# A change to a kernel

A Trainium2 kernel in Tile. Each change is traced through the code before it is run; then its result is given, and at the end why.

## The inputs

From the reference program:

~~~python
kernel_name = 'mk_xattn_ffn_d4_seqx_r8_e49e8a'
~~~

The reference program's inputs, by name, type and shape:

~~~text
x: float32 [8, 128, 128]
ctx_1024: float32 [8, 77, 128]
mask_Bx1xSxS2_if1: int32 [8, 1, 128, 77]
L0_xattn_w_q: float32 [128, 128]
L0_xattn_b_q: float32 [128]
L0_xattn_w_k: float32 [128, 128]
L0_xattn_b_k: float32 [128]
L0_xattn_w_v: float32 [128, 128]
L0_xattn_b_v: float32 [128]
L0_xattn_w_o: float32 [128, 128]
L0_xattn_b_o: float32 [128]
L0_ffn_gamma_x: float32 [128]
L0_ffn_gamma_slot: float32 [128]
L0_ffn_slot_embeds: float32 [8, 64, 128]
L0_ffn_w1: float32 [128, 512]
L0_ffn_w2: float32 [512, 128]
L1_xattn_ln_gamma: float32 [128]
L1_xattn_ln_beta: float32 [128]
L1_xattn_w_q: float32 [128, 1024]
L1_xattn_w_kv: float32 [128, 2048]
L1_xattn_w_out: float32 [1024, 128]
L1_xattn_b_out: float32 [128]
L1_xattn_gate: float32 [1]
L1_ffn_gate_w: float32 [128, 64]
L1_ffn_gate_b: float32 [64]
L1_ffn_w1: float32 [64, 128, 512]
L1_ffn_b1: float32 [64, 512]
L1_ffn_w2: float32 [64, 512, 128]
L1_ffn_b2: float32 [64, 128]
L2_xattn_Wq: float32 [128, 128]
L2_xattn_bq: float32 [128]
L2_xattn_Wk: float32 [128, 128]
L2_xattn_bk: float32 [128]
L2_xattn_Wv: float32 [128, 128]
L2_xattn_bv: float32 [128]
L2_xattn_Wo: float32 [128, 128]
L2_xattn_bo: float32 [128]
L2_xattn_g1: float32 [128]
L2_xattn_b1: float32 [128]
L2_xattn_W1: float32 [128, 512]
L2_xattn_bf1: float32 [512]
L2_xattn_W2: float32 [512, 128]
L2_xattn_bf2: float32 [128]
L2_xattn_g2: float32 [128]
L2_xattn_b2: float32 [128]
L2_ffn_Wqkv: float32 [6, 128, 3072]
L2_ffn_q_scale: float32 [6, 64]
L2_ffn_k_scale: float32 [6, 64]
L2_ffn_Wo: float32 [6, 1024, 128]
L2_ffn_ln_g: float32 [6, 128]
L2_ffn_ln_b: float32 [6, 128]
L2_ffn_W1: float32 [6, 128, 682]
L2_ffn_b1: float32 [6, 682]
L2_ffn_W2: float32 [6, 341, 128]
L2_ffn_b2: float32 [6, 128]
L3_xattn_ln_scale: float32 [128]
L3_xattn_ln_bias: float32 [128]
L3_xattn_Wq: float32 [128, 512]
L3_xattn_Wkv: float32 [128, 1024]
L3_xattn_Wo: float32 [512, 128]
L3_ffn_wqkv: float32 [2, 128, 1536]
L3_ffn_q_scale: float32 [2, 64]
L3_ffn_k_scale: float32 [2, 64]
L3_ffn_wo: float32 [2, 512, 128]
L3_ffn_ln_g: float32 [2, 128]
L3_ffn_ln_b: float32 [2, 128]
L3_ffn_w1: float32 [2, 128, 682]
L3_ffn_b1: float32 [2, 682]
L3_ffn_w2: float32 [2, 341, 128]
L3_ffn_b2: float32 [2, 128]
~~~

## The kernel

This version passes the check below. Parts that the changes do not touch are left out, as marked.

~~~python
# ... lines 1 to 4 stand in the diff
from concourse import mybir
from concourse.masks import make_identity
from concourse._compat import with_exitstack
F32 = mybir.dt.float32
BF16 = mybir.dt.bfloat16
I32 = mybir.dt.int32
U32 = mybir.dt.uint32
AF = mybir.ActivationFunctionType
ALU = mybir.AluOpType
AX = mybir.AxisListType
PSUM = bass.MemoryType.PSUM
DRAM = bass.MemoryType.DRAM
P = 128
B = 8
# ... lines 19 to 25 stand in the diff
        self.at, self.parts, self.n = {}, [], 0
    def add(self, name, a):
        a = np.asarray(a)
        a = a.reshape(a.shape[0], -1)
        self.at[name] = (self.n, a.shape[1])
        self.n += a.shape[1]
        self.parts.append(a)
    def array(self):
        return np.ascontiguousarray(np.concatenate(self.parts, axis=1))
def chunked(w):
    return w.reshape(-1, P, w.shape[-1]).transpose(1, 0, 2).reshape(P, -1)
def padded_rows(w, rows):
    out = np.zeros((rows,) + w.shape[1:], w.dtype)
    out[: w.shape[0]] = w
    return out
def gated_bias(b):
    return padded_rows_halves(b).reshape(6, P).T
def padded_rows_halves(b):
# ... lines 44 to 50 stand in the diff
    t = np.arange(P, dtype=np.float32)
    fr = t[:, None] * inv[None, :]
    fr = np.concatenate([fr, fr], -1)
    base = (half + np.float32(0.4 * 64)) / np.float32(1.4 * 64)
    power = (t - P // 2) / np.float32(window // 2)
    sc = base[None, :] ** power[:, None]
    sc = np.concatenate([sc, sc], -1)
    sign = np.where(np.arange(64) < 32, -1.0, 1.0).astype(np.float32)
    cos, sin = np.cos(fr), np.sin(fr) * sign
    return np.stack([8 * cos * sc, 8 * sin * sc, cos / sc, sin / sc], 1).astype(np.float32)
def shape_constants():
    c = Pack()
    p = np.arange(P)
    f = np.float32
    c.add("tri", (p[:, None] < p[None, :]).astype(f))
    c.add("shift", (p[:, None] == p[None, :] - 1).astype(f))
# ... lines 67 to 72 stand in the diff
    c.add("heads", (p[:, None] // 8 == np.arange(16)[None, :]).astype(f))
    inv = np.float32(1.0) / np.float32(10000.0) ** (np.arange(0, 8, 2, dtype=f) / np.float32(8))
    fr = np.repeat(p[:, None].astype(f) * inv[None, :], 2, axis=1)
    cos, sin = np.cos(fr), np.sin(fr) * np.tile(np.array([-1.0, 1.0], f), 4)
    s = f(1.0 / np.sqrt(8.0))
    c.add("rope", np.stack([cos * s, sin * s, cos, sin], 1).astype(f))
    c.add("xpos32", rotary_constants(32))
    c.add("xpos64", rotary_constants(64))
    return c
def laid_out(i):
    i = {k: np.asarray(v) for k, v in i.items()}
    cst = shape_constants()
    row = Pack()
# ... lines 86 to 92 stand in the diff
                 "L1_xattn_ln_gamma", "L1_xattn_ln_beta", "L3_xattn_ln_scale", "L3_xattn_ln_bias"):
        col.add(name, i[name].reshape(P, 1))
    col.add("L2_xattn_bf1", i["L2_xattn_bf1"].reshape(4, P).T)
    for m in ("L2_ffn", "L3_ffn"):
        col.add(m + "_ln_g", i[m + "_ln_g"].T)
        col.add(m + "_ln_b", i[m + "_ln_b"].T)
        col.add(m + "_b1", np.concatenate([gated_bias(b) for b in i[m + "_b1"]], 1))
    col.add("L1_ffn_b1", i["L1_ffn_b1"].reshape(NE, 4, P).transpose(2, 0, 1))
# ... lines 101 to 103 left out
    w0.add("L0_slots", chunked(i["L0_ffn_slot_embeds"].reshape(512, P)))
    w0.add("L0_w1", i["L0_ffn_w1"])
    w0.add("L0_w2", chunked(i["L0_ffn_w2"]))
    w1 = Pack()
    w1.add("L1_q", i["L1_xattn_w_q"])
    w1.add("L1_kv", i["L1_xattn_w_kv"])
    w1.add("L1_o", chunked(i["L1_xattn_w_out"]))
    w = Pack()
    w.add("L1_gate", i["L1_ffn_gate_w"])
    for name in ("Wq", "Wk", "Wv", "Wo", "W1"):
        w.add("L2_" + name, i["L2_xattn_" + name])
    w.add("L2_W2", chunked(i["L2_xattn_W2"]))
    w.add("L3_q", i["L3_xattn_Wq"])
# ... lines 117 to 124 stand in the diff
    experts = np.concatenate(
        [i["L1_ffn_w1"], i["L1_ffn_w2"].reshape(NE, 4, P, P).transpose(0, 2, 1, 3).reshape(NE, P, 512)], 2)
    arrays = {
        "x": i["x"], "mask": i["mask_Bx1xSxS2_if1"].reshape(B, P, KC),
        "ctxT": np.ascontiguousarray(i["ctx_1024"].reshape(B * KC, P).T),
        "cst": cst.array(), "row": row.array(), "col": col.array(), "w0": w0.array(), "w1": w1.array(),
        "w": w.array(),
        "experts": np.ascontiguousarray(experts), "expert_b2": i["L1_ffn_b2"],
        "l2a": l2a, "l2b": l2b, "l3a": l3a, "l3b": l3b,
    }
    return arrays, {"cst": cst.at, "row": row.at, "col": col.at, "w0": w0.at, "w1": w1.at, "w": w.at}
class Chip:
    def __init__(self, ctx, tc, a, at, early):
        self.tc, self.nc, self.a, self.at = tc, tc.nc, a, at
# ... lines 139 to 145 stand in the diff
        for h in range(2):
            nc.sync.dma_start(self.x[:, 4 * h : 4 * h + 4, :],
                              a["x"][4 * h : 4 * h + 4].rearrange("b s d -> s b d"))
        self.pack("col", self.keep)
        self.pack("w0", early)
        self.ctxT = self.keep.tile([P, B * KC], F32, name="ctxT_sb")
        nc.sync.dma_start(self.ctxT, a["ctxT"])
        self.pack("row", self.keep)
        self.pack("cst", self.keep)
        self.pack("w1", early)
        self.pack("w", self.keep)
        self.ident = self.keep.tile([P, P], F32, name="ident")
        make_identity(nc, self.ident)
        self.identb = self.keep.tile([P, P], BF16, name="identb")
        nc.vector.tensor_copy(self.identb, self.ident)
        self.ones = self.keep.tile([P, P], F32, name="ones")
        nc.gpsimd.memset(self.ones, 1.0)
        self.mhalf = self.keep.tile([P, 32], F32, name="mhalf")
        nc.gpsimd.memset(self.mhalf, -0.5)
    def pack(self, name, pool):
        src = self.a[name]
        t = pool.tile([P, src.shape[1]], F32, name="p_" + name)
        self.nc.sync.dma_start(t, src if src.shape[0] == P else src.to_broadcast([P, src.shape[1]]))
        self.packs[name] = t
# ... lines 170 to 177 stand in the diff
        self.turn ^= 1
        if self.turn:
            self.nc.vector.tensor_copy(out, in_)
        else:
            self.nc.scalar.copy(out, in_)
    def inv_root(self, out, v, n, least=None):
        nc = self.nc
        t = self.tiny.tile([P, n], F32, tag="var", name="var")
        if least is None:
            nc.gpsimd.tensor_scalar(t, v, EPS, None, ALU.add)
        else:
            nc.gpsimd.tensor_scalar(t, v, least, None, ALU.max)
        nc.gpsimd.tensor_tensor(out, t, self.mhalf[:, :n], ALU.pow)
    def normed(self, outs, ins):
        nc, n = self.nc, len(ins)
        mv = self.tiny.tile([P, n, 2], F32, tag="mv", name="mv")
        rstd = self.tiny.tile([P, n], F32, tag="rstd", name="rstd")
        for j, v in enumerate(ins):
            st = self.tiny.tile([P, 6], F32, tag="st", name="st")
            nc.vector.bn_stats(st, v)
            nc.vector.bn_aggr(mv[:, j, :], st)
        self.inv_root(rstd, mv[:, :, 1], n)
        for j, v in enumerate(ins):
            nc.vector.tensor_scalar(outs[j], v, mv[:, j, 0:1], rstd[:, j : j + 1], ALU.subtract, ALU.mult)
    def turned(self, ins, parts=P):
# ... lines 203 to 206 left out
    def x_half(self, h):
        return [self.x[:, 4 * h + j, :] for j in range(4)]
def spread(ap, n, at):
    ap = ap.unsqueeze(at)
    shape = list(ap.shape)
    shape[at] = n
    return ap.to_broadcast(shape)
def attend(c, pool, sc, nk, v, nh, av, by_head):
    nc = c.nc
    nm = c.tiny.tile([P, nh], F32, tag="nm", name="nm")
    nc.vector.tensor_reduce(nm, sc, AX.X, ALU.max, negate=True)
    pr = pool.tile([P, nh, nk], F32, tag="pr", name="pr", bufs=3)
# ... lines 219 to 224 left out
    tp = c.turned([pr[:, j, :] for j in range(nh)], nk)
# ... lines 226 to 239 left out
def attention_by_8(c, pool, b, qT, kT, v9, wo, bo, mask=None):
    nc = c.nc
    kb = pool.tile([P, 16, KC], F32, tag="kb", name="kb", bufs=2)
    nc.gpsimd.tensor_tensor(kb, spread(kT, 16, 1), spread(c.get("cst", "heads"), KC, 2), ALU.mult)
    av = c.bank("av", [P, 16, 9])
    for g in range(4):
        sc = c.bank("sc", [P, 4, KC])
        nc.tensor.matmul(sc, lhsT=qT, rhs=kb[:, 4 * g : 4 * g + 4, :], start=True, stop=True)
        src = sc
        if mask is not None:
            kept, fill = mask
# ... lines 251 to 256 left out
    oT = pool.tile([P, P], F32, tag="oT8", name="oT8", bufs=2)
# ... lines 258 to 266 left out
        ps = c.mm([KC, 4, P])
# ... lines 268 to 275 left out
def l0_xattn(c):
    nc, tc = c.nc, c.tc
    with tc.tile_pool(name="s_l0x", bufs=2, reuse_waits="tile") as pool, tc.tile_pool(
        name="s_l0x1", bufs=1, reuse_waits="tile"
    ) as once:
        mi = once.tile([P, B, KC], I32, name="mi")
        nc.sync.dma_start(mi, c.a["mask"].rearrange("b s k -> s b k"))
        mf = once.tile([P, B, KC], F32, name="mf")
        nc.vector.tensor_copy(mf, mi)
        fill = once.tile([P, B, KC], F32, name="fill")
        nc.vector.tensor_scalar(fill, mf, 0.0, -1e9, ALU.is_equal, ALU.mult)
        kept = once.tile([P, B, KC], F32, name="kept")
        nc.vector.tensor_scalar(kept, mf, 0.0, None, ALU.not_equal)
        kT = once.tile([P, B, KC], F32, name="kT")
        for h in range(2):
            ps = c.mm([P, 4 * KC])
            nc.tensor.matmul(ps, lhsT=c.get("w0", "L0_w_k"), rhs=c.ctxT[:, h * 4 * KC : (h + 1) * 4 * KC],
                             start=True, stop=True)
            nc.vector.tensor_scalar(kT[:, 4 * h : 4 * h + 4, :].rearrange("p b k -> p (b k)"), ps,
                                    c.get("col", "L0_xattn_b_k"), None, ALU.add)
        v9 = context_values_9(c, once, c.get("w0", "L0_w_v"), c.get("row", "L0_xattn_b_v"))
        for h in range(2):
            xh = pool.tile([P, 4, P], F32, name="xh")
            c.normed([xh[:, j, :] for j in range(4)], c.x_half(h))
            xT = pool.tile([P, 4, P], F32, name="xT")
            c.copy(xT, c.turned([xh[:, j, :] for j in range(4)]))
            ps = c.mm([P, 4 * P])
            nc.tensor.matmul(ps, lhsT=c.get("w0", "L0_w_q"), rhs=xT.rearrange("p b s -> p (b s)"),
                             start=True, stop=True)
            qT = pool.tile([P, 4 * P], F32, name="qT")
            nc.vector.tensor_scalar(qT, ps, c.get("col", "L0_xattn_b_q"), float(1.0 / np.sqrt(8.0)), ALU.add, ALU.mult)
            for j in range(4):
                b = 4 * h + j
                out = attention_by_8(c, pool, b, qT[:, j * P : (j + 1) * P], kT[:, b, :], v9[:, b],
                                     c.get("w0", "L0_w_o"), c.get("row", "L0_xattn_b_o"),
                                     (kept[:, b, :], fill[:, b, :]))
                nc.vector.tensor_tensor(c.x[:, b, :], c.x[:, b, :], out, ALU.add)
def row_scales(c, pool, src, n):
    nc = c.nc
    sq = pool.tile([P, n, P], F32, tag="rms_sq", name="rms_sq")
    nc.gpsimd.tensor_tensor(sq, src, src, ALU.mult)
    ss = c.tiny.tile([P, n], F32, tag="ss", name="ss")
# ... lines 318 to 322 left out
def l0_ffn(c):
    nc, tc = c.nc, c.tc
    with tc.tile_pool(name="s_l0f", bufs=2, reuse_waits="tile") as pool, tc.tile_pool(
        name="s_l0f1", bufs=1, reuse_waits="tile"
    ) as once:
        se = c.get("w0", "L0_slots").rearrange("p (c d) -> p c d", d=P)
        r = row_scales(c, pool, se, 4)
        sn = once.tile([P, 4, P], F32, name="sn")
# ... lines 331 to 339 left out
            xh = pool.tile([P, 4, P], F32, name="xh")
# ... lines 341 to 375 left out
        w2 = c.get("w0", "L0_w2").rearrange("p (c d) -> p c d", d=P)
        for b in range(B):
            hT = pool.tile([P, 4, 512], F32, tag="hT", name="hT")
# ... lines 379 to 393 left out
def attention_by_64(c, pool, b, qT, kb, v, nch, nk, wo, bias=None, mask=None, by_head=False):
# ... lines 395 to 397 left out
        sc = c.bank("sc", [P, 4, nk])
# ... lines 399 to 404 left out
        av = c.bank("av", [P, 4, 65])
        attend(c, pool, sc, nk, lambda j: v[:, 4 * g + j, :], 4, av, by_head)
        divided(c, o[:, 4 * g : 4 * g + 4, :], av, 4, 64)
    of = o.rearrange("p h d -> p (h d)")
    oT = pool.tile([P, nch, P], F32, tag="oT64", name="oT64", bufs=2)
# ... lines 410 to 417 left out
def xattn_64(c, name, nch, wq, wkv, wo, gamma, beta, bias, finish):
    nc, tc = c.nc, c.tc
    inner = nch * P
    with tc.tile_pool(name=name, bufs=2, reuse_waits="tile") as pool, tc.tile_pool(
        name=name + "1", bufs=1, reuse_waits="tile"
# ... lines 423 to 441 left out
            xh = pool.tile([P, 4, P], F32, name="xh")
# ... lines 443 to 447 left out
            qT = pool.tile([P, nch, 4 * P], F32, name="qT", bufs=1)
# ... lines 449 to 458 left out
def l1_xattn(c):
    nc = c.nc
    tg = c.keep.tile([P, 1], F32, name="tg")
    nc.scalar.activation(tg, c.get("row", "L1_xattn_gate"), AF.Tanh)
    def finish(b, out):
        nc.vector.scalar_tensor_tensor(c.x[:, b, :], out, tg, c.x[:, b, :], ALU.mult, ALU.add)
    xattn_64(c, "s_l1x", 8, c.get("w1", "L1_q"), c.get("w1", "L1_kv"), c.get("w1", "L1_o").rearrange("p (c d) -> p c d", d=P),
             c.get("col", "L1_xattn_ln_gamma"), c.get("col", "L1_xattn_ln_beta"),
             c.get("row", "L1_xattn_b_out"), finish)
def l3_xattn(c):
    nc = c.nc
    def finish(b, out):
        nc.vector.tensor_tensor(c.x[:, b, :], c.x[:, b, :], out, ALU.add)
    xattn_64(c, "s_l3x", 4, c.get("w", "L3_q"), c.get("w", "L3_kv"),
             c.get("w", "L3_o").rearrange("p (c d) -> p c d", d=P),
             c.get("col", "L3_xattn_ln_scale"), c.get("col", "L3_xattn_ln_bias"), None, finish)
def l1_ffn(c, wpool):
    nc, tc = c.nc, c.tc
    G = 2
    with tc.tile_pool(name="s_l1f", bufs=2, reuse_waits="tile") as pool, tc.tile_pool(
        name="s_l1f1", bufs=1, reuse_waits="tile"
    ) as once, tc.tile_pool(name="s_l1fd", bufs=1, space=DRAM) as dram:
        n_rows = NE * CAP + B * P * TOPK
        rows = dram.tile([n_rows, P], F32, name="expert_rows")
        ys = dram.tile([NE * CAP, P], F32, name="expert_ys")
# ... lines 484 to 487 left out
        b2 = once.tile([NE, P], F32, name="b2")
        nc.sync.dma_start(b2, c.a["expert_b2"])
        xh = once.tile([P, B, P], F32, name="xh_all")
# ... lines 491 to 496 left out
                nc.tensor.matmul(lp[:, 4 * h + j, :], lhsT=c.ident, rhs=c.get("row", "L1_ffn_gate_b"),
                                 start=True, stop=False)
# ... lines 499 to 518 left out
            nc.vector.tensor_tensor(hot[:, k], spread(c.get("cst", "iota"), B, 1),
                                    ef[:, :, k : k + 1].to_broadcast([P, B, NE]), ALU.is_equal)
# ... lines 521 to 523 left out
        before = once.tile([P, B, NE], F32, name="before")
# ... lines 525 to 528 left out
        nc.tensor.matmul(pp, lhsT=c.get("cst", "tri"), rhs=chosen, start=True, stop=False)
# ... lines 530 to 567 left out
        slots = once.tile([P, NE * CAP], F32, name="slots")
# ... lines 569 to 611 left out
def rope_8(c, pool, out, src, which, n, parts):
    nc = c.nc
    tab = c.get("cst", "rope", 16 * which, 16)[:parts]
    t1 = pool.tile([P, n * 16, 8], F32, tag="rope1", name="rope1")
    t2 = pool.tile([P, n * 16, 8], F32, tag="rope2", name="rope2")
# ... lines 617 to 620 left out
    for k in range(2):
        st = tab[:, 8:16].rearrange("p (i t) -> p i t", t=2)[:, :, k]
# ... lines 623 to 626 left out
def l2_xattn(c):
    nc, tc = c.nc, c.tc
    with tc.tile_pool(name="s_l2x", bufs=2, reuse_waits="tile") as pool, tc.tile_pool(
        name="s_l2x1", bufs=1, reuse_waits="tile"
    ) as once:
        kT = once.tile([P, B, KC], F32, name="kT")
# ... lines 633 to 639 left out
            nc.vector.tensor_tensor(kt[:KC], ps, spread(c.get("row", "L2_xattn_bk")[:KC], 4, 1), ALU.add)
# ... lines 641 to 647 left out
        w2 = c.get("w", "L2_W2").rearrange("p (c d) -> p c d", d=P)
        for h in range(2):
            xh = pool.tile([P, 4, P], F32, name="xh")
# ... lines 651 to 657 left out
            nc.vector.tensor_tensor(qt, ps, spread(c.get("row", "L2_xattn_bq"), 4, 1), ALU.add)
            qr = pool.tile([P, 4, P], F32, tag="qr", name="qr")
            rope_8(c, pool, qr, qt, 0, 4, P)
            qT = pool.tile([P, 4, P], F32, name="qT")
# ... lines 662 to 672 left out
            hT = pool.tile([P, 4, 4 * P], F32, name="hT")
# ... lines 674 to 677 left out
                nc.vector.tensor_scalar(hT[:, k, :], ps, c.get("col", "L2_xattn_bf1", k, 1), 0.0, ALU.add, ALU.max)
# ... lines 679 to 681 left out
                nc.tensor.matmul(out, lhsT=c.ident, rhs=c.get("row", "L2_xattn_bf2"), start=True, stop=False)
# ... lines 683 to 689 left out
def affine_norm(c, out, src, g, b):
    c.normed([out[:, j, :] for j in range(4)], [src[:, j, :] for j in range(4)])
    c.nc.gpsimd.tensor_tensor(out, out, spread(c.get("row", g), 4, 1), ALU.mult)
    c.nc.gpsimd.tensor_tensor(out, out, spread(c.get("row", b), 4, 1), ALU.add)
def rotated(c, pool, out, ps, cos, sin):
    nc = c.nc
    sq = pool.tile([P, 8, 64], F32, tag="sq", name="sq")
    nc.scalar.activation(sq, ps, AF.Square)
    ss = c.tiny.tile([P, 8], F32, tag="ss8", name="ss8")
    nc.vector.tensor_reduce(ss, sq, AX.X, ALU.add)
    r = c.tiny.tile([P, 8], F32, tag="r8", name="r8")
    c.inv_root(r, ss, 8, 1e-24)
    t1 = pool.tile([P, 8, 64], F32, tag="rot1", name="rot1")
    nc.vector.tensor_tensor(t1, ps, spread(cos, 8, 1), ALU.mult)
    t2 = pool.tile([P, 8, 64], F32, tag="rot2", name="rot2")
    nc.vector.tensor_tensor(t2.rearrange("p h (t d) -> p h t d", t=2),
                            ps.rearrange("p h (t d) -> p h t d", t=2)[:, :, ::-1, :],
# ... lines 707 to 713 stand in the diff
        name="s1_" + name, bufs=1, reuse_waits="tile"
    ) as once:
        band = once.tile([P, 4, P], BF16, name="band")
        nc.vector.tensor_copy(band, spread(c.get("cst", f"band{window}"), 4, 1))
        kbs = [once.tile([P, nch, 2, P], F32, name=f"kb{i}") for i in range(2)]
        for kb in kbs:
            nc.gpsimd.memset(kb[64:128, :, 0, :], 0.0)
            nc.gpsimd.memset(kb[0:64, :, 1, :], 0.0)
        vs = [values_with_ones(c, once, P, [1, nh, 65], f"v{i}")[:, 0] for i in range(2)]
        y = once.tile([P, B, P], F32, name="y_res")
        for h in range(2):
            c.normed([y[:, 4 * h + j, :] for j in range(4)], c.x_half(h))
        xpos = c.get("cst", f"xpos{window}").rearrange("p (k d) -> p k d", d=64)
        for l in range(depth):
            wqkv = wpool.tile([P, 3 * inner], F32, tag="wqkv", name="wqkv")
            nc.sync.dma_start(wqkv, wa[l])
# ... lines 730 to 737 stand in the diff
                nc.gpsimd.tensor_tensor(rot[:, 2 * k, :], xpos[:, 2 * k, :], s, ALU.mult)
                for t in range(2):
                    lo, hi = 32 * t, 32 * (1 - t)
                    nc.gpsimd.tensor_tensor(rot[:, 2 * k + 1, lo : lo + 32], xpos[:, 2 * k + 1, lo : lo + 32],
                                            s[:, hi : hi + 32], ALU.mult)
            for h in range(2):
                hs = pool.tile([P, 4, P], F32, tag="hs", name="hs")
                tp = c.turned([y[:, 4 * h + j, :] for j in range(4)])
                nc.vector.tensor_copy(hs[0:64], tp[0:64])
                nc.gpsimd.memset(hs[64:128, :, 0:1], 0.0)
                nc.scalar.copy(hs[64:128, :, 1:P], tp[64:128, :, 0 : P - 1])
                for j in range(4):
                    b = 4 * h + j
                    kb, v = kbs[b % 2], vs[b % 2]
                    qT = pool.tile([P, nch, P], F32, tag="qT", name="qT")
                    for kind in range(2):
                        for g in range(nch // 4):
# ... lines 755 to 757 left out
                            t = pool.tile([P, 8, 64], F32, tag="qk", name="qk")
                            rotated(c, pool, t, ps, rot[:, 2 * kind, :], rot[:, 2 * kind + 1, :])
                            tf = t.rearrange("p h d -> p (h d)")
                            tp = c.turned([tf[:, k * P : (k + 1) * P] for k in range(4)])
# ... lines 762 to 771 left out
                    out = attention_by_64(c, pool, b, lambda k: qT[:, k, :], lambda k: kb[:, k], v, nch, P, wo,
                                          mask=band, by_head=True)
                    nc.vector.tensor_tensor(y[:, b, :], y[:, b, :], out, ALU.add)
            for h in range(2):
                ps = c.mm([P, 4, 64])
                nc.tensor.matmul(ps, lhsT=c.get("cst", "shift"), rhs=y[:, 4 * h : 4 * h + 4, 64:P], start=True, stop=True)
                sh = pool.tile([P, 4, P], F32, tag="sh", name="sh")
                nc.gpsimd.tensor_copy(sh[:, :, 0:64], y[:, 4 * h : 4 * h + 4, 0:64])
                nc.scalar.copy(sh[:, :, 64:P], ps)
                sn = pool.tile([P, 4, P], F32, tag="sn", name="sn")
                c.normed([sn[:, j, :] for j in range(4)], [sh[:, j, :] for j in range(4)])
                hT = pool.tile([P, 4, P], F32, tag="hT", name="hT")
                nc.vector.tensor_scalar(hT, c.turned([sn[:, j, :] for j in range(4)]),
                                        c.get("col", name + "_ln_g", l, 1), c.get("col", name + "_ln_b", l, 1),
                                        ALU.mult, ALU.add)
                hf = hT.rearrange("p b s -> p (b s)")
# ... lines 788 to 794 stand in the diff
                    pa = c.bank("sc", [P, 4 * P])
                    nc.tensor.matmul(pa[:m], lhsT=w1[:, lo : lo + m], rhs=hf, start=True, stop=True)
                    nc.vector.scalar_tensor_tensor(act[:m, k, :], pa[:m], c.get("col", name + "_b1", 6 * l + k, 1)[:m],
                                                   gl[:m], ALU.add, ALU.mult)
# ... lines 799 to 827 stand in the diff
    import concourse.bacc as _bacc
    from concourse.bass_utils import run_bass_kernel_spmd as _run
    arrays, at = laid_out(inputs)
    nc = _bacc.Bacc("TRN2", target_bir_lowering=False, num_devices=1)
    arrays = {f"in_{n}_dram": v for n, v in arrays.items()}
    a = {n[3:-5]: nc.dram_tensor(n, v.shape, mybir.dt.from_np(v.dtype), kind="ExternalInput").ap()
         for n, v in arrays.items()}
    out = nc.dram_tensor("out_0_dram", (B, P, P), F32, kind="ExternalOutput").ap()
# ... lines 836 to 839 left out
~~~

## The check

Each version is built for the chip and then run in the instruction-level simulator with its race detector on. The run must end, and the outputs must be finite and agree with the reference within bounds. A version can fail by a data race, a semaphore race, a deadlock, NaN or inf, wrong values, a read of memory that it has not written, or a refusal by the build. The simulator fills memory that was never written with NaN and refuses most reads of bytes that still belong to an earlier tile. Tile gives a tile its slot at its first write; tiles of one tag take their slots in the order in which the code first writes them, while other ready work may be reordered; a deadlock over slots is found when the kernel is built.

## Change 1, to the kernel above

~~~diff
--- before.py
+++ after.py
@@ -1,4 +1,5 @@
-from contextlib import ExitStack
+import heapq
+from contextlib import ExitStack, contextmanager
 import numpy as np
 import concourse.bass as bass
 import concourse.tile as tile
@@ -19,7 +20,8 @@
 KC = 77
 EPS = 1e-5
 HID = 341
-HCH = [(0, 128), (128, 128), (256, 85)]
+HB = HID + 1
+HCH = [(0, 128), (128, 128), (256, 86)]
 NE, CAP, TOPK = 64, 64, 3
 class Pack:
     def __init__(self):
@@ -44,7 +46,11 @@
     out = np.zeros((2, 3 * P), b.dtype)
     out[0, :HID] = b[:HID]
     out[1, :HID] = b[HID:]
+    out[:, HID] = 1 / 16, 16
     return out
+def with_unit(u):
+    z = np.zeros((u.shape[0], 1), u.dtype)
+    return np.concatenate([u[:, :HID], z, u[:, HID:], z], 1)
 def rotary_constants(window):
     half = np.arange(0, 64, 2, dtype=np.float32)
     inv = (np.float32(1.0) / np.float32(10000.0) ** (half / np.float32(64))).astype(np.float32)
@@ -67,6 +73,7 @@
     for w in (32, 64):
         d = p[:, None] - p[None, :]
         c.add(f"band{w}", np.where((d >= 0) & (d <= w), 0.0, -1e30).astype(f))
+        c.add(f"bandT{w}", np.where((d <= 0) & (d >= -w), 0.0, -1e30).astype(f))
     c.add("iota", np.broadcast_to(np.arange(NE, dtype=f), (P, NE)))
     t = np.arange(B)[None, :, None] * P + p[:, None, None]
     c.add("spare", (NE * CAP + t * TOPK + np.arange(TOPK)[None, None, :]).astype(f))
@@ -86,7 +93,7 @@
     for name in ("L0_xattn_b_v", "L0_xattn_b_o", "L1_xattn_b_out", "L1_xattn_gate", "L1_ffn_gate_b",
                  "L2_xattn_bq", "L2_xattn_bk", "L2_xattn_bv", "L2_xattn_bo", "L2_xattn_g1",
                  "L2_xattn_b1", "L2_xattn_bf2", "L2_xattn_g2", "L2_xattn_b2", "L2_ffn_q_scale",
-                 "L2_ffn_k_scale", "L2_ffn_b2", "L3_ffn_q_scale", "L3_ffn_k_scale", "L3_ffn_b2"):
+                 "L2_ffn_k_scale", "L3_ffn_q_scale", "L3_ffn_k_scale"):
         row.add(name, i[name].reshape(1, -1))
     col = Pack()
     for name in ("L0_xattn_b_q", "L0_xattn_b_k", "L0_ffn_gamma_x", "L0_ffn_gamma_slot",
@@ -117,8 +124,8 @@
     w.add("L3_kv", i["L3_xattn_Wkv"])
     w.add("L3_o", chunked(i["L3_xattn_Wo"]))
     def local(m, qkv, wo, a, b):
-        rest = [np.concatenate([chunked(o), u, chunked(padded_rows(d, 3 * P))], 1)
-                for o, u, d in zip(i[m + wo], i[m + a], i[m + b])]
+        rest = [np.concatenate([chunked(o), with_unit(u), chunked(padded_rows(np.concatenate([d, e[None]]), 3 * P))], 1)
+                for o, u, d, e in zip(i[m + wo], i[m + a], i[m + b], i[m + "b2"])]
         return np.ascontiguousarray(i[m + qkv]), np.stack(rest)
     l2a, l2b = local("L2_ffn_", "Wqkv", "Wo", "W1", "W2")
     l3a, l3b = local("L3_ffn_", "wqkv", "wo", "w1", "w2")
@@ -139,7 +146,6 @@
         nc = self.nc
         self.keep = ctx.enter_context(tc.tile_pool(name="keep", bufs=1))
         self.tiny = ctx.enter_context(tc.tile_pool(name="tiny", bufs=6))
-        self.ps = ctx.enter_context(tc.tile_pool(name="ps", bufs=2, space=PSUM))
         self.turn = 0
         self.packs = {}
         self.x = self.keep.tile([P, B, P], F32, name="x_res")
@@ -170,8 +176,13 @@
     def get(self, pack, name, lo=0, n=None):
         o, size = self.at[pack][name]
         return self.packs[pack][:, o + lo : o + (size if n is None else lo + n)]
-    def bank(self, tag, shape, bufs=2):
-        return self.ps.tile(shape, F32, tag=tag, name=tag, bufs=bufs)
+    @contextmanager
+    def banks(self, name, **bufs):
+        with self.tc.tile_pool(name=name, bufs=1, space=PSUM, reuse_waits="tile") as self.ps:
+            self.bufs = bufs
+            yield
+    def bank(self, tag, shape):
+        return self.ps.tile(shape, F32, tag=tag, name=tag, bufs=self.bufs[tag])
     def mm(self, shape):
         return self.bank("mm", shape)
     def copy(self, out, in_):
@@ -707,7 +718,7 @@
                             spread(sin.rearrange("p (t d) -> p t d", t=2), 8, 1), ALU.mult)
     nc.gpsimd.tensor_tensor(t1, t1, t2, ALU.add)
     nc.gpsimd.tensor_tensor(out, t1, spread(r, 64, 2), ALU.mult)
-def local_layers(c, name, depth, nch, window, wa, wb, wpool):
+def local_layers_any(c, name, depth, nch, window, wa, wb, wpool):
     nc, tc = c.nc, c.tc
     nh, inner = 2 * nch, nch * P
     with tc.tile_pool(name="s_" + name, bufs=2, reuse_waits="tile") as pool, tc.tile_pool(
@@ -730,8 +741,8 @@
             wr = wpool.tile([P, wb.shape[2]], F32, tag="wrest", name="wrest")
             nc.sync.dma_start(wr, wb[l])
             wo = wr[:, 0:inner].rearrange("p (c d) -> p c d", d=P)
-            w1 = wr[:, inner : inner + 2 * HID]
-            w2 = wr[:, inner + 2 * HID :].rearrange("p (c d) -> p c d", d=P)
+            w1 = wr[:, inner : inner + 2 * HB]
+            w2 = wr[:, inner + 2 * HB :].rearrange("p (c d) -> p c d", d=P)
             rot = pool.tile([P, 4, 64], F32, tag="rot", name="rot")
             for k, sname in enumerate(("_q_scale", "_k_scale")):
                 s = c.get("row", name + sname, 64 * l, 64)
@@ -788,7 +799,7 @@
                 act = pool.tile([P, 3, 4 * P], F32, tag="act", name="act")
                 for k, (lo, m) in enumerate(HCH):
                     pg = c.mm([P, 4 * P])
-                    nc.tensor.matmul(pg[:m], lhsT=w1[:, HID + lo : HID + lo + m], rhs=hf, start=True, stop=True)
+                    nc.tensor.matmul(pg[:m], lhsT=w1[:, HB + lo : HB + lo + m], rhs=hf, start=True, stop=True)
                     gl = pool.tile([P, 4 * P], F32, tag="gl", name="gl")
                     nc.scalar.activation(gl[:m], pg[:m], AF.Gelu, bias=c.get("col", name + "_b1", 6 * l + 3 + k, 1)[:m],
                                          scale=1.0)
@@ -799,29 +810,416 @@
                 for j in range(4):
                     b = 4 * h + j
                     out = c.bank("av", [P, P])
-                    nc.tensor.matmul(out, lhsT=c.ident, rhs=c.get("row", name + "_b2", P * l, P), start=True, stop=False)
                     for k, (lo, m) in enumerate(HCH):
                         nc.tensor.matmul(out, lhsT=act[:m, k, j * P : (j + 1) * P], rhs=w2[:m, k, :],
-                                         start=False, stop=(k == 2))
+                                         start=(k == 0), stop=(k == 2))
                     nc.vector.tensor_tensor(y[:, b, :], y[:, b, :], out, ALU.add)
         for h in range(2):
             nc.gpsimd.tensor_tensor(c.x[:, 4 * h : 4 * h + 4, :], c.x[:, 4 * h : 4 * h + 4, :],
                                     y[:, 4 * h : 4 * h + 4, :], ALU.add)
+class Val:
+    def __init__(self, tag, make):
+        self.tag, self.make, self.got, self.left = tag, make, None, 0
+        self.writer, self.readers = None, []
+    def __call__(self):
+        if self.got is None:
+            self.got = self.make()
+        return self.got
+class Step:
+    def __init__(self, rank, ns, emit, mode):
+        self.rank, self.ns, self.emit, self.mode = rank, ns, emit, mode
+        self.wants, self.gives, self.vals, self.opens = 0, [], [], []
+        self.ready, self.start, self.engine = 0.0, None, None
+class Plan:
+    TAIL = {"PE": 230.0, "DVE": 130.0, "ACT": 160.0, "POOL": 110.0, "SP": 2000.0}
+    SAME = {"PE": 0.0, "DVE": 110.0, "ACT": 130.0, "POOL": 50.0, "SP": 0.0}
+    DRAIN = 110.0
+    TABLE = 1290.0
+    def __init__(self, tc, rooms):
+        self.tc, self.rooms, self.steps = tc, dict(rooms), []
+    def fixed(self, tile):
+        return Val(None, lambda: tile)
+    def val(self, tag, make):
+        return Val(tag, make)
+    def add(self, ns, emit, reads=(), writes=(), mode=None):
+        s = Step(len(self.steps), ns, emit, mode)
+        before = set()
+        for v in reads:
+            if v.writer is not None:
+                before.add(v.writer)
+        for v in writes:
+            if v.writer is None and v.tag is not None:
+                s.opens.append(v)
+            if v.writer is not None:
+                before.add(v.writer)
+            before.update(v.readers)
+        for v in reads:
+            v.readers.append(s)
+        for v in writes:
+            v.writer, v.readers = s, []
+        s.vals = list({id(v): v for v in (*reads, *writes) if v.tag is not None}.values())
+        for v in s.vals:
+            v.left += 1
+        for d in before:
+            d.gives.append(s)
+        s.wants = len(before)
+        self.steps.append(s)
+    def arranged(self):
+        rooms, free = self.rooms, dict.fromkeys(self.TAIL, 0.0)
+        mode = dict.fromkeys(self.TAIL)
+        came = {e: [] for e in self.TAIL}
+        times = [0.0]
+        done, coming = [], []
+        def offer(s):
+            heapq.heappush(coming, (s.ready, s.rank, s))
+            heapq.heappush(times, s.ready)
+        for s in self.steps:
+            if not s.wants:
+                offer(s)
+        back = []
+        while times:
+            t = heapq.heappop(times)
+            while back and back[0][0] <= t:
+                rooms[heapq.heappop(back)[2]] += 1
+            while coming and coming[0][0] <= t:
+                s = heapq.heappop(coming)[2]
+                for e in s.ns:
+                    heapq.heappush(came[e], (s.rank, s))
+            for e in free:
+                if free[e] > t:
+                    continue
+                kept, pick = [], None
+                while came[e]:
+                    rank, s = heapq.heappop(came[e])
+                    if s.start is not None:
+                        continue
+                    need = {}
+                    for v in s.opens:
+                        need[v.tag] = need.get(v.tag, 0) + 1
+                    if all(rooms[k] >= n for k, n in need.items()):
+                        pick = s
+                        break
+                    kept.append((rank, s))
+                for k in kept:
+                    heapq.heappush(came[e], k)
+                if pick is None:
+                    continue
+                s = pick
+                for v in s.opens:
+                    rooms[v.tag] -= 1
+                ns = s.ns[e]
+                if s.mode is not None:
+                    if mode[e] is not None and mode[e] != s.mode:
+                        ns += self.DRAIN if e == "PE" else self.TABLE
+                    mode[e] = s.mode
+                s.start, s.engine = t, e
+                free[e] = t + ns
+                heapq.heappush(times, free[e])
+                done.append(s)
+                end = free[e] + self.TAIL[e]
+                for v in s.vals:
+                    v.left -= 1
+                    if not v.left:
+                        heapq.heappush(back, (end, s.rank, v.tag))
+                        heapq.heappush(times, end)
+                for g in s.gives:
+                    same = len(g.ns) == 1 and e in g.ns
+                    g.ready = max(g.ready, free[e] + (self.SAME if same else self.TAIL)[e])
+                    g.wants -= 1
+                    if not g.wants:
+                        offer(g)
+        assert len(done) == len(self.steps), f"{len(done)} of {len(self.steps)} steps, rooms {rooms}"
+        return done
+    def emit(self):
+        with self.tc.manual_schedule():
+            for s in self.arranged():
+                s.emit(s.engine)
+class Local:
+    def __init__(self, c, name, depth, nch, window, wa, wb, wpool, pool, once):
+        self.c, self.name, self.nch, self.pool = c, name, nch, pool
+        self.wa, self.wb, self.wpool, self.inner = wa, wb, wpool, nch * P
+        nc = c.nc
+        self.band = once.tile([P, 4, P], BF16, name="band")
+        nc.vector.tensor_copy(self.band, spread(c.get("cst", f"bandT{window}"), 4, 1))
+        self.xpos = c.get("cst", f"xpos{window}").rearrange("p (k d) -> p k d", d=64)
+        self.y = once.tile([P, B, P], F32, name="y_res")
+        for h in range(2):
+            c.normed([self.y[:, 4 * h + j, :] for j in range(4)], c.x_half(h))
+        self.sizes = {}
+        rooms = dict(c.bufs)
+        rooms.update(self.BUFS)
+        self.plan = Plan(c.tc, rooms)
+        self.ys = [self.plan.fixed(self.y[:, b, :]) for b in range(B)]
+        for l in range(depth):
+            self.weights(l)
+            for h in range(2):
+                hs = self.shifted(h)
+                for j in range(4):
+                    self.attention(4 * h + j, hs, j)
+                self.gated(l, h)
+        self.plan.emit()
+        for h in range(2):
+            nc.gpsimd.tensor_tensor(c.x[:, 4 * h : 4 * h + 4, :], c.x[:, 4 * h : 4 * h + 4, :],
+                                    self.y[:, 4 * h : 4 * h + 4, :], ALU.add)
+    BUFS = {"w": 2, "rot": 2, "hs": 2, "sq": 2, "t1": 8, "t2": 3, "ss": 3, "ir_x": 3, "ir_r": 3, "ir_t": 3, "qk": 3,
+            "qT": 6, "v": 6, "pr": 4, "ln": 2, "rec": 2, "oT": 3, "sh": 2, "sn": 2, "st": 2, "mv": 2, "va": 2, "hT": 2,
+            "gl": 3, "act": 3}
+    def tile(self, tag, shape):
+        pool = self.pool
+        return self.plan.val(tag, lambda: pool.tile(shape, F32, tag=tag, name=tag, bufs=self.BUFS[tag]))
+    def bank(self, tag, shape):
+        c = self.c
+        return self.plan.val(tag, lambda: c.bank(tag, shape))
+    def copy(self, out, in_, reads, writes, ns=500, dve=None):
+        nc = self.c.nc
+        def emit(e):
+            if e == "ACT":
+                nc.scalar.copy(out(), in_())
+            else:
+                nc.vector.tensor_copy(out(), in_())
+        self.plan.add({"ACT": ns} if dve is None else {"ACT": ns, "DVE": dve}, emit, reads, writes)
+    def turn(self, v, reads, parts=4):
+        c, nc = self.c, self.c.nc
+        tp = self.bank("tp", [P, 4, P])
+        def emit(e):
+            for k in range(parts):
+                nc.tensor.transpose(tp()[:, k, :], v(k), c.ident)
+        self.plan.add({"PE": 490}, emit, reads, [tp], "full")
+        return tp
+    def weights(self, l):
+        c, nc, inner, plan = self.c, self.c.nc, self.inner, self.plan
+        wa, wb, xpos = self.wa, self.wb, self.xpos
+        n = wb.shape[2]
+        wq = plan.val("w", lambda: self.wpool.tile([P, 3 * inner], F32, tag="wqkv", name="wqkv"))
+        wr = Val(None, lambda: self.wpool.tile([P, n], F32, tag="wrest", name="wrest"))
+        plan.add({"SP": 6000}, lambda e: nc.sync.dma_start(wq(), wa[l]), [], [wq])
+        plan.add({"SP": 5000}, lambda e: nc.sync.dma_start(wr(), wb[l]), [], [wr])
+        self.wqkv, self.wr = wq, wr
+        self.wo = lambda: wr()[:, 0:inner].rearrange("p (c d) -> p c d", d=P)
+        self.w1 = lambda: wr()[:, inner : inner + 2 * HB]
+        self.w2 = lambda: wr()[:, inner + 2 * HB :].rearrange("p (c d) -> p c d", d=P)
+        rot = self.tile("rot", [P, 4, 64])
+        def emit(e):
+            for k, sname in enumerate(("_q_scale", "_k_scale")):
+                s = c.get("row", self.name + sname, 64 * l, 64)
+                nc.gpsimd.tensor_tensor(rot()[:, 2 * k, :], xpos[:, 2 * k, :], s, ALU.mult)
+                for t in range(2):
+                    lo, hi = 32 * t, 32 * (1 - t)
+                    nc.gpsimd.tensor_tensor(rot()[:, 2 * k + 1, lo : lo + 32],
+                                            xpos[:, 2 * k + 1, lo : lo + 32], s[:, hi : hi + 32], ALU.mult)
+        plan.add({"POOL": 2000}, emit, [], [rot])
+        self.rot = rot
+    def shifted(self, h):
+        nc, plan = self.c.nc, self.plan
+        hs = self.tile("hs", [P, 4, P])
+        y = self.y
+        tp = self.turn(lambda k: y[:, 4 * h + k, :], self.ys[4 * h : 4 * h + 4])
+        plan.add({"POOL": 150}, lambda e: nc.gpsimd.memset(hs()[64:128, :, 0:1], 0.0), [], [hs])
+        self.copy(lambda: hs()[0:64], lambda: tp()[0:64], [tp], [hs])
+        self.copy(lambda: hs()[64:128, :, 1:P], lambda: tp()[64:128, :, 0 : P - 1], [tp], [hs])
+        return hs
+    def projected(self, hs, j, o):
+        nc = self.c.nc
+        ps, wqkv = self.bank("mm", [P, 512]), self.wqkv
+        self.plan.add({"PE": 860}, lambda e: nc.tensor.matmul(
+            ps(), lhsT=hs()[:, j, :], rhs=wqkv()[:, o : o + 512], start=True, stop=True), [hs, wqkv], [ps], "full")
+        return ps
+    def queries_keys(self, hs, j):
+        c, nc, plan, nch, inner, rot = self.c, self.c.nc, self.plan, self.nch, self.inner, self.rot
+        ng = nch // 4
+        n = 16 * ng
+        ss = self.tile("ss", [P, n])
+        ts = []
+        for kind in range(2):
+            for g in range(ng):
+                ps = self.projected(hs, j, kind * inner + g * 512)
+                sq, t1, t2 = self.tile("sq", [P, 8, 64]), self.tile("t1", [P, 8, 64]), self.tile("t2", [P, 8, 64])
+                lo = 8 * (kind * ng + g)
+                def emits(ps=ps, sq=sq, t1=t1, t2=t2, lo=lo, kind=kind):
+                    heads = lambda: ps().rearrange("p (h d) -> p h d", d=64)
+                    halves = lambda v: v.rearrange("p h (t d) -> p h t d", t=2)
+                    sin = lambda: spread(rot()[:, 2 * kind + 1, :].rearrange("p (t d) -> p t d", t=2), 8, 1)
+                    yield lambda e: nc.scalar.activation(sq(), heads(), AF.Square)
+                    yield lambda e: nc.vector.tensor_tensor(t1(), heads(), spread(rot()[:, 2 * kind, :], 8, 1),
+                                                            ALU.mult)
+                    yield lambda e: nc.vector.tensor_tensor(halves(t2()), halves(heads())[:, :, ::-1, :], sin(),
+                                                            ALU.mult)
+                    yield lambda e: nc.vector.tensor_reduce(ss()[:, lo : lo + 8], sq(), AX.X, ALU.add)
+                    yield lambda e: nc.gpsimd.tensor_tensor(t1(), t1(), t2(), ALU.add)
+                e = emits()
+                plan.add({"ACT": 500}, next(e), [ps], [sq])
+                plan.add({"DVE": 600}, next(e), [ps, rot], [t1])
+                plan.add({"DVE": 600}, next(e), [ps, rot], [t2])
+                plan.add({"DVE": 600}, next(e), [sq], [ss])
+                plan.add({"POOL": 1300}, next(e), [t1, t2], [t1])
+                ts.append(t1)
+        r = self.inv_root(ss, n)
+        out = []
+        for i in range(2 * ng):
+            t, t1 = self.tile("qk", [P, 8, 64]), ts[i]
+            plan.add({"POOL": 1005}, lambda e, t=t, t1=t1, i=i: nc.gpsimd.tensor_tensor(
+                t(), t1(), spread(r()[:, 8 * i : 8 * i + 8], 64, 2), ALU.mult), [t1, r], [t])
+            tp = self.turn(lambda k, t=t: t().rearrange("p h d -> p (h d)")[:, k * P : (k + 1) * P], [t])
+            qT = self.tile("qT", [P, 4, P])
+            self.copy(qT, tp, [tp], [qT])
+            out.append(qT)
+        return out[:ng], out[ng:]
+    def inv_root(self, ss, n):
+        nc, plan = self.c.nc, self.plan
+        xh, r = self.tile("ir_x", [P, n]), self.tile("ir_r", [P, n])
+        plan.add({"DVE": 110}, lambda e: nc.vector.tensor_scalar(xh(), ss(), 1e-24, -0.5, ALU.max, ALU.mult), [ss], [xh])
+        plan.add({"DVE": 110}, lambda e: nc.vector.tensor_scalar(
+            r().bitcast(I32), xh().bitcast(I32), -0.5, float(0x5F3759DF - 2**30 - 2**22), ALU.mult, ALU.add), [xh], [r])
+        for _ in range(3):
+            t = self.tile("ir_t", [P, n])
+            plan.add({"DVE": 110}, lambda e, t=t: nc.vector.tensor_tensor(t(), r(), r(), ALU.mult), [r], [t])
+            plan.add({"DVE": 110}, lambda e, t=t: nc.vector.tensor_tensor(t(), t(), xh(), ALU.mult), [t, xh], [t])
+            plan.add({"DVE": 110}, lambda e, t=t: nc.vector.scalar_tensor_tensor(
+                r(), t(), 1.5, r(), ALU.add, ALU.mult), [t, r], [r])
+        return r
+    def values(self, hs, j):
+        out = []
+        for g in range(self.nch // 4):
+            ps = self.projected(hs, j, 2 * self.inner + g * 512)
+            v = self.tile("v", [P, 512])
+            self.copy(v, ps, [ps], [v])
+            out.append(v)
+        return out
+    def attention(self, b, hs, j):
+        c, nc, plan, nch = self.c, self.c.nc, self.plan, self.nch
+        qTs, kTs = self.queries_keys(hs, j)
+        vs = self.values(hs, j)
+        wo, wr, y = self.wo, self.wr, self.ys[b]
+        oTs = []
+        for g in range(nch // 4):
+            qT, kT, v = qTs[g], kTs[g], vs[g]
+            sc = [self.bank("sc", [P, 4, P]) for _ in range(2)]
+            def scores(e, sc=sc, qT=qT, kT=kT):
+                for s in range(2):
+                    nc.tensor.matmul(sc[s](), lhsT=c.identb, rhs=self.band, start=True, stop=False)
+                for k in range(4):
+                    for s in range(2):
+                        lo = 64 * s
+                        nc.tensor.matmul(sc[s]()[:, k, :], lhsT=kT()[lo : lo + 64, k, :], rhs=qT()[lo : lo + 64, k, :],
+                                         start=False, stop=(k == 3))
+            plan.add({"PE": 1450}, scores, [qT, kT], sc, "full")
+            prs = []
+            for s in range(2):
+                pr = self.tile("pr", [P, 4, P])
+                plan.add({"ACT": 500}, lambda e, pr=pr, s=s, sc=sc: nc.scalar.activation(pr(), sc[s](), AF.Exp),
+                         [sc[s]], [pr], "exp")
+                prs.append(pr)
+            sm, av = self.bank("sm", [P, 4, P]), self.bank("av", [P, 4, P])
+            def sums(e, sm=sm, prs=prs):
+                for s in range(2):
+                    nc.tensor.matmul(sm()[64 * s : 64 * s + 64], lhsT=c.ones[:, 0:64], rhs=prs[s](), start=True,
+                                     stop=True)
+            def outputs(e, av=av, prs=prs, v=v):
+                for k in range(4):
+                    for s in range(2):
+                        h = 2 * k + s
+                        nc.tensor.matmul(av()[64 * s : 64 * s + 64, k, :], lhsT=v()[:, 64 * h : 64 * h + 64],
+                                         rhs=prs[s]()[:, k, :], start=True, stop=True)
+            plan.add({"PE": 900}, sums, prs, [sm], "columns")
+            plan.add({"PE": 900}, outputs, [*prs, v], [av], "columns")
+            ln, rec, oT = self.tile("ln", [P, 4, P]), self.tile("rec", [P, 4, P]), self.tile("oT", [P, 4, P])
+            plan.add({"ACT": 500}, lambda e, ln=ln, sm=sm: nc.scalar.activation(ln(), sm(), AF.Ln), [sm], [ln], "exp")
+            plan.add({"ACT": 500}, lambda e, ln=ln, rec=rec: nc.scalar.activation(rec(), ln(), AF.Exp, scale=-1.0),
+                     [ln], [rec], "exp")
+            plan.add({"DVE": 600}, lambda e, av=av, rec=rec, oT=oT: nc.vector.tensor_tensor(oT(), av(), rec(), ALU.mult),
+                     [av, rec], [oT])
+            oTs.append(oT)
+        out = self.bank("mm", [P, P])
+        for g, oT in enumerate(oTs):
+            def project(e, g=g, oT=oT):
+                for k in range(4):
+                    nc.tensor.matmul(out(), lhsT=oT()[:, k, :], rhs=wo()[:, 4 * g + k, :],
+                                     start=(g == 0 and k == 0), stop=(4 * g + k == nch - 1))
+            plan.add({"PE": 890}, project, [oT, wr], [out], "full")
+        plan.add({"DVE": 195}, lambda e: nc.vector.tensor_tensor(y(), y(), out(), ALU.add), [out, y], [y])
+    def gated(self, l, h):
+        c, nc, plan, y, name = self.c, self.c.nc, self.plan, self.y, self.name
+        ys, w1, w2, wr = self.ys[4 * h : 4 * h + 4], self.w1, self.w2, self.wr
+        ps = self.bank("mm", [P, 4, 64])
+        plan.add({"PE": 430}, lambda e: nc.tensor.matmul(
+            ps(), lhsT=c.get("cst", "shift"), rhs=y[:, 4 * h : 4 * h + 4, 64:P], start=True, stop=True), ys, [ps], "full")
+        sh = self.tile("sh", [P, 4, P])
+        plan.add({"POOL": 500}, lambda e: nc.gpsimd.tensor_copy(sh()[:, :, 0:64], y[:, 4 * h : 4 * h + 4, 0:64]), ys, [sh])
+        self.copy(lambda: sh()[:, :, 64:P], ps, [ps], [sh], 330)
+        sn = self.tile("sn", [P, 4, P])
+        st, mv, va = self.tile("st", [P, 4, 6]), self.tile("mv", [P, 4, 2]), self.tile("va", [P, 8])
+        for k in range(4):
+            plan.add({"DVE": 180}, lambda e, k=k: nc.vector.bn_stats(st()[:, k, :], sh()[:, k, :]), [sh], [st])
+        for k in range(4):
+            plan.add({"DVE": 85}, lambda e, k=k: nc.vector.bn_aggr(mv()[:, k, :], st()[:, k, :]), [st], [mv])
+        plan.add({"POOL": 330}, lambda e: nc.gpsimd.tensor_scalar(va()[:, 0:4], mv()[:, :, 1], EPS, None, ALU.add),
+                 [mv], [va])
+        plan.add({"POOL": 1040}, lambda e: nc.gpsimd.tensor_tensor(va()[:, 4:8], va()[:, 0:4], c.mhalf[:, 0:4], ALU.pow),
+                 [va], [va])
+        for k in range(4):
+            plan.add({"DVE": 257}, lambda e, k=k: nc.vector.tensor_scalar(
+                sn()[:, k, :], sh()[:, k, :], mv()[:, k, 0:1], va()[:, 4 + k : 5 + k], ALU.subtract, ALU.mult),
+                [sh, mv, va], [sn])
+        hT = self.tile("hT", [P, 4, P])
+        tp = self.turn(lambda k: sn()[:, k, :], [sn])
+        plan.add({"DVE": 600}, lambda e: nc.vector.tensor_scalar(
+            hT(), tp(), c.get("col", name + "_ln_g", l, 1), c.get("col", name + "_ln_b", l, 1), ALU.mult, ALU.add),
+            [tp], [hT])
+        hf = lambda: hT().rearrange("p b s -> p (b s)")
+        bias = lambda k: c.get("col", name + "_b1", 6 * l + k, 1)
+        pgs, gls, acts = [], [], []
+        for k, (lo, m) in enumerate(HCH):
+            pg = self.bank("mm", [P, 4 * P])
+            plan.add({"PE": 860}, lambda e, pg=pg, lo=lo, m=m: nc.tensor.matmul(
+                pg()[:m], lhsT=w1()[:, HB + lo : HB + lo + m], rhs=hf(), start=True, stop=True), [hT, wr], [pg], "full")
+            pgs.append(pg)
+            gls.append(self.tile("gl", [P, 4 * P]))
+        def gates(e):
+            for k, (lo, m) in enumerate(HCH):
+                nc.scalar.activation(gls[k]()[:m], pgs[k]()[:m], AF.Gelu, bias=bias(3 + k)[:m], scale=1.0)
+        plan.add({"ACT": 1600}, gates, pgs, gls, "gelu")
+        for k, (lo, m) in enumerate(HCH):
+            pa, act, gl = self.bank("mm", [P, 4 * P]), self.tile("act", [P, 4 * P]), gls[k]
+            plan.add({"PE": 860}, lambda e, pa=pa, lo=lo, m=m: nc.tensor.matmul(
+                pa()[:m], lhsT=w1()[:, lo : lo + m], rhs=hf(), start=True, stop=True), [hT, wr], [pa], "full")
+            plan.add({"DVE": 750}, lambda e, k=k, m=m, pa=pa, act=act, gl=gl: nc.vector.scalar_tensor_tensor(
+                act()[:m], pa()[:m], bias(k)[:m], gl()[:m], ALU.add, ALU.mult), [pa, gl], [act])
+            acts.append(act)
+        out = self.bank("mm", [P, 4, P])
+        for j in range(4):
+            def down(e, j=j):
+                for k, (lo, m) in enumerate(HCH):
+                    nc.tensor.matmul(out()[:, j, :], lhsT=acts[k]()[:m, j * P : (j + 1) * P], rhs=w2()[:m, k, :],
+                                     start=(k == 0), stop=(k == 2))
+            plan.add({"PE": 670}, down, [*acts, wr], [out], "full")
+        plan.add({"DVE": 600}, lambda e: nc.vector.tensor_tensor(
+            y[:, 4 * h : 4 * h + 4, :], y[:, 4 * h : 4 * h + 4, :], out(), ALU.add), [out, *ys], ys)
+def local_layers(c, name, depth, nch, window, wa, wb, wpool):
+    with c.tc.tile_pool(name="s_" + name, bufs=2, reuse_waits="tile") as pool, c.tc.tile_pool(
+        name="s1_" + name, bufs=1, reuse_waits="tile"
+    ) as once:
+        Local(c, name, depth, nch, window, wa, wb, wpool, pool, once)
 @with_exitstack
 def tile_layers(ctx: ExitStack, tc: tile.TileContext, a, at, out):
     nc = tc.nc
     with tc.tile_pool(name="w_early", bufs=1, side="right") as early:
         c = Chip(ctx, tc, a, at, early)
-        l0_xattn(c)
-        l0_ffn(c)
-        l1_xattn(c)
+        with c.banks("ps0", mm=2, tp=2, sc=2, av=2):
+            l0_xattn(c)
+            l0_ffn(c)
+            l1_xattn(c)
     with tc.tile_pool(name="w_experts", bufs=8, side="right", reuse_waits="tile") as we:
-        l1_ffn(c, we)
+        with c.banks("ps1", mm=2, tp=2, sc=2, av=2):
+            l1_ffn(c, we)
     with tc.tile_pool(name="w_local", bufs=2, side="right", reuse_waits="tile") as wl:
-        l2_xattn(c)
-        local_layers(c, "L2_ffn", 6, 8, 32, a["l2a"], a["l2b"], wl)
-        l3_xattn(c)
-        local_layers(c, "L3_ffn", 2, 4, 64, a["l3a"], a["l3b"], wl)
+        with c.banks("ps2", mm=2, tp=2, sc=2, av=2):
+            l2_xattn(c)
+        with c.banks("ps3", mm=3, tp=1, sc=2, av=1, sm=1):
+            local_layers(c, "L2_ffn", 6, 8, 32, a["l2a"], a["l2b"], wl)
+        with c.banks("ps4", mm=2, tp=2, sc=2, av=2):
+            l3_xattn(c)
+        with c.banks("ps5", mm=3, tp=1, sc=2, av=1, sm=1):
+            local_layers(c, "L3_ffn", 2, 4, 64, a["l3a"], a["l3b"], wl)
     for h in range(2):
         nc.sync.dma_start(out[4 * h : 4 * h + 4].rearrange("b s d -> s b d"), c.x[:, 4 * h : 4 * h + 4, :])
 def kernel(**inputs):
~~~

### Trace

1. Hunks in order.
- Imports: `heapq`, `contextmanager`.
- `HB = 342`; the last `HCH` chunk becomes (256, 86).
- Bias row 341 becomes 1/16 and 16; `with_unit` adds a zero column per half of W1.
- New constant `bandT{w}`.
- `L2_ffn_b2` and `L3_ffn_b2` leave `row`; b2 becomes row 341 of W2.
- The single PSUM pool `ps` is replaced by `banks()` pools ps0 to ps5, with `bufs` per tag.
- The old function is renamed `local_layers_any` and edited; `tile_layers` no longer calls it.
- New `Val`, `Step`, `Plan`, `Local`: SBUF tags of `BUFS`, PSUM tags mm, tp, sc, av, sm, emitted under `manual_schedule`.
- `tile_layers` opens the bank pools.

2. The unit row. Columns 341 and 683 of `with_unit(u)` are zero, so partition 85 of chunk 2 gives `pg` = 0 and `pa` = 0. The gate is Gelu(0 + 16) = 16 and `act` = (0 + 1/16)·16 = 1. Row 341 of W2 is `e`, at partition 85 of chunk 2, inside `w2()[:m]` with m = 86. Widths: inner + 684 + 384, matching `2 * HB`. The bias b2 is added once.

3. Banks. ps0, 1, 2, 4: 2+2+2+2 = 8. ps3, ps5: 3+1+2+1+1 = 8, each tile at most 512 fp32, one bank. The tag inside `turned` and any bank in `l1_ffn` are in lines left out; `mm`, `sc`, `av` are printed.

4. SBUF for L2 (nch 8, inner 1024), bytes per partition. Tags of 2048: hs 2, sq 2, t1 8, t2 3, qk 3, qT 6, v 6, pr 4, ln 2, rec 2, oT 3, sh 2, sn 2, hT 2, gl 3, act 3 = 53 slots = 108544. rot 2048; ss, ir_x, ir_r, ir_t 4·3·128 = 1536; st, mv, va about 320; `once` 4096 + 1024. Subtotal 117568. `w_local`: 2·(12288 + 2092·4) = 41312, running total 158880. `keep`: x 4096, ctxT 2464, ident, identb, ones, mhalf 1408. cst: tri, shift, four bands 768 columns, iota 64, spare 24, heads 16, rope 32, xpos 512 = 1416 columns = 5664. Pack `w`: 64 + 512 + 512 + 512 + 512 + 1024 + 512 = 3648 columns, about 14592, with W1 512 wide. `row`: about 128·10 + 64 + 1024 columns, about 9500; `col` under 500. The sum is near 197000 against about 208 KiB = 212992, some 15 KiB under; `tiny` is small.

5. Can `arranged` finish? Rooms: `gates` opens three `gl` (room 3) and reads three `pg` (mm = 3). A `pg` holds a bank until all three exist. Other mm holders are `ps` (freed by sq, t1, t2 or v steps), attention `out` (freed by the add into y) and `pa` (which needs `gl`). Could a `pa` take a bank before `gates`? Its matmul depends only on `[hT, wr]`, like `pg`. PE picks lowest rank among steps with room; all six become ready together, the three `pg` rank lower and need the same tag, so a `pa` fits only once every `pg` is placed. For h = 1, `hT` follows attention of b 4..7; h = 0 steps rank lower. A lookahead `ps` holding mm while t1 (8) is full: t1 needs `r`, needing all four `ss` writes of a batch, needing four `ps`. Lower rank wins each freed bank, and a later `ps` runs ahead only when earlier ones are placed or not ready. Partial batches: h = 1 of a layer can lead, and layer l+1 h = 0 ranks above it. A batch holds 4 t1, so two batches in order fit in 8. Partial holdings from two streams could starve, for example 3+3+2; this depends on the timed simulation and is not settled by hand. The assertion would refuse the build.

6. `wr` has tag None, so rooms ignore it. All six `SP` steps for `wr` are ready at time 0. SP: wq0 at 0, wr0 at 6000, wq1 at 11000, wr1 at 17000. At 22000 `wq` of layer 2 lacks a "w" room (2 taken), so it is kept and `wr` of layer 2 is picked; then wr3, wr4, wr5 by about 42000 ns. Layer 0 takes far longer: 8 batches of over 15000 ns of PE time.

7. The pool: `self.wpool.tile(..., tag="wrest")` in `w_local` with `bufs=2`. wr2 needs the slot of wr0, released after layer 0's last `down`. That can happen: layer 0 needs only wq0 and wr0. wr3 needs the slot of wr1, released after layer 1: also possible. wr4 needs the slot of wr2, released after layer 2's `project` and `down`. Layer 2 needs wq2, whose `nc.sync.dma_start` is emitted later, once the plan frees a "w" room after layer 0's last `projected`. Emitted SP order: wq0, wr0, wq1, wr1, wr2, wr3, wr4, wr5, wq2, wq3, wq4, wq5.

8. Does that order bind? `emit` runs inside `manual_schedule`, and each engine has one instruction stream; the Trainium skill, "DMA: Bandwidth & Descriptors", says a DMA's semaphore wait happens on the issuing sequencer before dispatch. With SP in emitted order, wr4 waits for layer 2, layer 2 waits for wq2, and wq2 sits behind wr4: a cycle. Could reordering rescue it? Different tags may in general be reordered, wq2 ahead of wr4; the purpose of `manual_schedule` as written is to keep the order of `arranged`. A further cycle arises earlier under fixed order: none, since wr2 and wr3 resolve as in step 7. For L3, depth 2 fits both slots.

9. Remaining accesses. `scores`: band matmul `start=True` covers the whole bank, then K = 64 matmuls accumulate; row tile 0 writes `sc[0]`, row tile 64 writes `sc[1]`, separate banks. `bandT` keeps key ≤ query within the window, and the diagonal keeps every sum positive. `sums` and `outputs` write partitions 0..63 and 64..127; each `start=True, stop=True` matmul clears bits, never data, and nothing accumulates. `project` g = 0 and 1 accumulate into `out`; other groups use other banks. Exp without a maximum: unit vectors times 8 and xpos scales, where sc_q/sc_k is base^((tq−tk)/(window // 2)) inside the band; outside it, −1e30 dominates a finite score.

10. `inv_root`: `xh` = −ss/2 has its sign bit set, so as int32 it is bits(ss/2) − 2^31; times −0.5 gives 2^30 − bits(ss)/2 + 2^22; adding the constant leaves 0x5F3759DF − bits(ss)/2. Three Newton steps r(1.5 + xh·r²) absorb fp32 rounding. GpSimd operands (`t1`, `t2`, `mv`, `va`, `y`) are all SBUF. `hs` column 0 on partitions 64..127 is set by the memset before the copies.

11. Weighing. The arithmetic, banks and space close. The untagged `wr` gives a cycle on SP in L2: wr4 before wq2 with two slots, certain when emitted order is kept, found at build. The room starvation of step 5 is only possible. The forecast is a deadlock over the `wrest` slots.

Verdict before the run: it deadlocks (chance of passing: 17 in 100).

### Result

The version deadlocked.

~~~text
DeadlockException: Deadlock detected!
Tile wrest_5541 (needed by I-5542, InstDMACopy from kernel.py::996) is waiting for a slot of tag 'wrest' (without tag= or offset=, a tile's tag is its name) of pool 'w_local' (bufs=2); all of that tag's slots are held by wrest_5453, wrest_5492.
If the tiles on a line above must be live at the same time, raise bufs= for their tag or give some of them another tag.
  line 1234, in kernel: with tile.TileContext(nc) as tc:
~~~

## Trying a fix

Steps 6 to 8 found this: `wrest_5453` and `wrest_5492` fill the two `w_local` slots, and `wrest_5541` is the untagged `wr` emitted too early, though the message names no layer. `wr` needs a plan room counted like `wq`'s.

~~~diff
--- before.py
+++ after.py
@@ -962,5 +962,5 @@
             nc.gpsimd.tensor_tensor(c.x[:, 4 * h : 4 * h + 4, :], c.x[:, 4 * h : 4 * h + 4, :],
                                     self.y[:, 4 * h : 4 * h + 4, :], ALU.add)
-    BUFS = {"w": 2, "rot": 2, "hs": 2, "sq": 2, "t1": 8, "t2": 3, "ss": 3, "ir_x": 3, "ir_r": 3, "ir_t": 3, "qk": 3,
+    BUFS = {"w": 2, "wr": 2, "rot": 2, "hs": 2, "sq": 2, "t1": 8, "t2": 3, "ss": 3, "ir_x": 3, "ir_r": 3, "ir_t": 3, "qk": 3,
             "qT": 6, "v": 6, "pr": 4, "ln": 2, "rec": 2, "oT": 3, "sh": 2, "sn": 2, "st": 2, "mv": 2, "va": 2, "hT": 2,
             "gl": 3, "act": 3}
@@ -992,5 +992,5 @@
         n = wb.shape[2]
         wq = plan.val("w", lambda: self.wpool.tile([P, 3 * inner], F32, tag="wqkv", name="wqkv"))
-        wr = Val(None, lambda: self.wpool.tile([P, n], F32, tag="wrest", name="wrest"))
+        wr = plan.val("wr", lambda: self.wpool.tile([P, n], F32, tag="wrest", name="wrest"))
         plan.add({"SP": 6000}, lambda e: nc.sync.dma_start(wq(), wa[l]), [], [wq])
         plan.add({"SP": 5000}, lambda e: nc.sync.dma_start(wr(), wb[l]), [], [wr])
~~~

Each later `wrest` DMA is now emitted only after the last `project` or `down` of the tile two layers back, so the slot's release never lies behind the wait. No space is added. `arranged` must still finish with one more room to count; its assertion held for L2 before, and the new timing could starve `t1` or `mm`. Numeric faults hidden by the build error remain the larger risk. Chance of passing: 84 in 100.

The patched version passed the check.

The run confirms that with `wr` counted as a room, `arranged` finishes and the build and simulator pass; nothing was run on a chip. The patch cures the fault. It gives up the load orders that place a third `wrest` load before a slot's last readers; that every such order would deadlock was not shown. The run does not show which layer's load the message meant. The other printed untagged values, `fixed`, wrap tiles that already exist.

## Why change 1 failed

The message gives the limit: a tag cannot hold more live tiles than its `bufs`. A further tile waits for a slot, and the build deadlocks when the readers that must free one wait, directly or through the emitted order, for work placed behind that load. `add` leaves a value without a plan tag out of `opens` and `vals`, so `arranged` bounded the `wq` loads by `"w": 2` and the `wr` loads by nothing. Before the change, each `wrest` load was written inside the layer loop, after the previous layer's readers.

On a chip. The build stops while the instructions are being ordered, so no program exists and nothing reaches a chip.

The trace in hindsight. Steps 6 and 7 decided it: untagged `wr` against `bufs=2`. Whether the cycle of step 8, wr4 before wq2, is the reported one stays open: all six `wr` loads are written early in layer 0, so the tile numbers do not tell which load waits. Step 7's "also possible" for wr3 and step 8's "earlier under fixed order: none" were not shown. `arranged` can place a `projected` matmul of layer 2, which needs wq2, on PE ahead of layer 1's last `down`, and the cycle then closes already at wr3. Step 8 rested on a guess about `manual_schedule`, and steps 3 and 4 on left-out lines. The patched version keeps the other rooms and the arithmetic, so its pass settles, for this check, that the rooms of step 5 do not starve and that the tiles of step 4 fit. The sum in step 4 is too low: `row` names twelve vectors of 128 columns, not ten, and `col` is not under 500 bytes, since `L1_ffn_b1` alone has 64·4 columns, or 1024 bytes. Those additions are small against the margin. The list of `mm` holders in step 5 leaves out two banks of `gated`: the shift `ps`, freed by its copy into `sh`, and the `out` of `down`.

To carry over. Where a hand-written planner emits a fixed order under `manual_schedule`, find each pool tag from which more tiles are drawn than its `bufs`, and check that the planner counts them in its rooms or otherwise emits each load after the readers that free its slot. Look first at loads with no inputs, which are ready at once and run ahead of the readers that free the slot.
